# A change to a kernel

A Trainium2 kernel in Tile for eight cores. Each change is traced through the code before it is run; then its result is given, and at the end why.

## The inputs

From the reference program:

~~~python
kernel_name = 'mk_flamingo_gated_d1_seqx_r4_4456f3'
~~~

The reference program's inputs, by name, type and shape, before any split over the cores:

~~~text
x: bfloat16 [32, 112, 512]
ctx_512: bfloat16 [32, 375, 128]
g_xattn: bfloat16 [1]
g_ffn: bfloat16 [1]
L0_xattn_Wq: bfloat16 [2048, 512]
L0_xattn_w_kc_q: bfloat16 [16, 128, 384]
L0_xattn_w_kc_kv: bfloat16 [16, 128, 128]
L0_xattn_W_qr: bfloat16 [16, 384, 64]
L0_xattn_W_kr: bfloat16 [16, 128, 64]
L0_xattn_Wo: bfloat16 [512, 2048]
L0_ffn_w1: bfloat16 [2048, 512]
L0_ffn_w2: bfloat16 [512, 2048]
~~~

## The kernel

This version passes the check below.

~~~python
import contextlib
import numpy as np
import concourse.bass as bass
import concourse.tile as tile
from concourse import mybir
from concourse.libnrt import PhysicalAddress, get_dma_mask_from_physical, logical_to_physical_core_id
BF = mybir.dt.bfloat16
F32 = mybir.dt.float32
F16 = mybir.dt.float16
I16 = mybir.dt.int16
I32 = mybir.dt.int32
AF = mybir.ActivationFunctionType
ALU = mybir.AluOpType
AX = mybir.AxisListType
ALL = [list(range(8))]
C8 = ("core_a", "core_b", "hbm")
B, S, L, D, DC, H, CQ, R = 4, 112, 375, 512, 128, 16, 384, 64
T = B * S
HID = 2048
MAGIC = 1536.0
LAG = 4
SUM_LO, SUM_HI = 1e-25, 1e25
def input_shard_spec():
    return {
        "x": (C8, None, None),
        "ctx_512": (C8, None, None),
        "L0_xattn_Wq": (("core_a", "core_b"), "hbm"),
        "L0_xattn_w_kc_kv": (C8, None, None),
        "L0_xattn_W_qr": (C8, None, None),
        "L0_xattn_W_kr": (C8, None, None),
        "L0_xattn_Wo": (None, C8),
        "L0_ffn_w1": (C8, None),
        "L0_ffn_w2": (C8, None),
    }
def _tables():
    import ml_dtypes
    def rope(length, dim):
        inv = (1.0 / 10000.0 ** (np.arange(0, dim, 2, dtype=np.float32) / np.float32(dim))).astype(np.float32)
        f = np.arange(length, dtype=np.float32)[:, None] * inv[None, :]
        return np.repeat(np.sin(f), 2, -1), np.repeat(np.cos(f), 2, -1)
    sq, cq = rope(S, CQ)
    chunks = [np.arange(0, 128), np.r_[128:192, 320:384], np.arange(192, 320)]
    idx = np.arange(CQ)
    part = (idx + 192) % CQ
    sgn = np.where(idx < 192, 1.0, -1.0)
    sp = sq[:, part] * sgn[None, :]
    cos = np.stack([cq[:, c].T for c in chunks], 1)
    sin = np.stack([sp[:, c].T for c in chunks], 1)
    qt = np.stack([cos, sin], 1).astype(ml_dtypes.bfloat16)
    sk, ck = rope(L, DC)
    sks = sk * np.where(np.arange(DC) < 64, -1.0, 1.0)[None, :]
    kt = np.stack([ck.reshape(125, 3, DC), sks.reshape(125, 3, DC)], 1).astype(ml_dtypes.bfloat16)
    return qt, kt, np.eye(128).astype(ml_dtypes.bfloat16)
def kernel(tc, ins, outs):
    nc = tc.nc
    out = outs[0]
    qt_np, kt_np, id_np = _tables()
    qt_d = nc.inline_tensor(qt_np.reshape(128, -1), name="qrope_tab")
    kt_d = nc.inline_tensor(kt_np.reshape(125, -1), name="krope_tab")
    id_d = nc.inline_tensor(id_np, name="ident_tab")
    PS = bass.MemoryType.PSUM
    pid = nc.sync.partition_id()
    V, A, G, PE = nc.vector, nc.scalar, nc.gpsimd, nc.tensor
    with contextlib.ExitStack() as es:
        const = es.enter_context(tc.tile_pool(name="const", bufs=1))
        pA = es.enter_context(tc.tile_pool(name="psA", bufs=4, space=PS))
        pB = es.enter_context(tc.tile_pool(name="psB", bufs=2, space=PS))
        pC = es.enter_context(tc.tile_pool(name="psC", bufs=2, space=PS))
        def psA(shape, dt=F32):
            return pA.tile(shape, dt, name="pa_t", tag="a")
        def psB(shape, dt=F32):
            return pB.tile(shape, dt, name="pb_t", tag="b")
        def psC(shape, dt=F32):
            return pC.tile(shape, dt, name="pc_t", tag="c")
        exp_ = es.enter_context(tc.tile_pool(name="ex", bufs=3))
        pa_cm = tc.tile_pool(name="pa", bufs=1)
        pa = pa_cm.__enter__()
        pw_cm = tc.tile_pool(name="pwq", bufs=1)
        pwq = pw_cm.__enter__()
        dmy = const.tile([128, 2], F32, name="dmy")
        wz = const.tile([128, 512], BF, name="wz")
        def warm(n, cols=512):
            for _ in range(n):
                PE.matmul(psA([128, 512])[:, 0:cols], wz[:, 0:128], wz[:, 0:cols], start=True, stop=True)
        def ordered(*engines):
            return tc.manual_schedule(engines={getattr(mybir.EngineType, e) for e in engines})
        xt = const.tile([S, B, D], BF, name="xt")
        xv = ins["x"].rearrange("b p d -> p b d")
        nc.sync.dma_start(out=xt[:, 0:2], in_=xv[:, 0:2])
        A.dma_start(out=xt[:, 2:4], in_=xv[:, 2:4])
        wqs = pwq.tile([128, 4, 256], BF, name="wqs", tag="s0")
        A.dma_start(out=wqs[:], in_=ins["L0_xattn_Wq"].rearrange("(h p) d -> p h d", p=128))
        ident = const.tile([128, 128], BF, name="ident")
        nc.sync.dma_start(out=ident[:], in_=id_d[:, :])
        wqr = pa.tile([128, 6, R], BF, name="wqr")
        nc.sync.dma_start(out=wqr[:], in_=ins["L0_xattn_W_qr"].rearrange("h q r -> (h q) r").rearrange("(c p) r -> p c r", p=128))
        wkr = pa.tile([128, 2, R], BF, name="wkr")
        nc.sync.dma_start(out=wkr[:], in_=ins["L0_xattn_W_kr"].rearrange("h d r -> d h r"))
        wkq = [pa.tile([128, 4, CQ], BF, name=f"wkq{i}") for i in range(4)]
        wkqv = ins["L0_xattn_w_kc_q"].rearrange("(a p) k q -> p k a q", p=4)
        wkc = [pa.tile([128, 4, 2, 64], BF, name=f"wkc{i}") for i in range(4)]
        qtab = pa.tile([128, 2, 3, S], BF, name="qtab")
        ctx = pa.tile([125, B, 3, DC], BF, name="ctx")
        ktab = pa.tile([125, 2, 3, DC], BF, name="ktab")
        nc.sync.dma_start(out=wkq[0][:], in_=wkqv[0])
        nc.sync.dma_start(out=qtab[:].rearrange("p a b c -> p (a b c)"), in_=qt_d[:, :])
        nc.sync.dma_start(out=wkq[1][:], in_=wkqv[1])
        gx = const.tile([128, 2], BF, name="gx")
        nc.sync.dma_start(out=gx[:, 0:1], in_=ins["g_xattn"][:].partition_broadcast(128))
        nc.sync.dma_start(out=gx[:, 1:2], in_=ins["g_ffn"][:].partition_broadcast(128))
        late = []
        late.append(nc.sync.dma_start(out=wkq[2][:], in_=wkqv[2]))
        late.append(nc.sync.dma_start(out=wkq[3][:], in_=wkqv[3]))
        late.append(nc.sync.dma_start(out=ctx[:], in_=ins["ctx_512"].rearrange("b (p c) d -> p b c d", p=125)))
        late.append(nc.sync.dma_start(out=ktab[:].rearrange("p a b c -> p (a b c)"), in_=kt_d[:, :]))
        wo = pwq.tile([128, 4, 256], BF, name="wo", tag="s2")
        late.append(nc.sync.dma_start(out=wo[:], in_=ins["L0_xattn_Wo"].rearrange("(c p) k -> p c k", p=128)))
        wkv = pa.tile([128, 2, DC], BF, name="wkv")
        late.append(nc.sync.dma_start(out=wkv[:], in_=ins["L0_xattn_w_kc_kv"].rearrange("h k d -> k h d")))
        mhalf = const.tile([128, 4], F32, name="mhalf")
        ones = const.tile([128, 128], F32, name="ones")
        kvr = const.tile([125, B, 3, 130], BF, name="kvr")
        kvT = const.tile([128, B, 3, 125], BF, name="kvT")
        def gather(dst, src):
            with tc.collective(replica_groups=ALL, shared_outs=[dst], sems=1) as cc:
                (recv,) = cc.sems
                inc = cc.remote_dma_broadcast_einops(dst, src, remote_sem=recv, repeat="R p f -> S p R f")
                cc.wait_inc(recv, inc, acquire=[dst])
        wqT_mine = [pa.tile([128, 256], BF, name=f"wqTm{p}") for p in range(4)]
        wqT = [pa.tile([128, 8, 256], BF, name=f"wqT{p}") for p in range(4)]
        m_mine = pa.tile([128, 2, 3, DC], BF, name="m_mine")
        m_all = pa.tile([128, 8, 2 * 3 * DC], BF, name="m_all")
        m4 = m_all[:].rearrange("p r (a b c) -> p r a b c", a=2, b=3)
        mc = pa.tile([128, 8, 2, DC], BF, name="mc")
        mcv = mc[:].rearrange("p (r t) a c -> p t r a c", t=2)
        m4v = m4.rearrange("p (r t) a b c -> p t r a b c", t=2)
        st1 = pa.tile([S, B, 6], F32, name="st1")
        mv1 = pa.tile([S, B, 2], F32, name="mv1")
        rs1 = pa.tile([S, B], F32, name="rs1")
        xnT = pa.tile([128, 4, T], BF, name="xnT")
        wqrT = pa.tile([64, 2, CQ], BF, name="wqrT")
        wkrT = pa.tile([64, 2, DC], BF, name="wkrT")
        xn = [pa.tile([S, D], BF, name=f"xn{b}") for b in range(B)]
        def ln1(b):
            V.tensor_scalar(xn[b][:], xt[:, b, :], mv1[:, b, 0:1], rs1[:, b:b + 1], ALU.subtract, ALU.mult)
        def ln1_tr(b):
            pt = psC([128, 4, S], BF)
            for c in range(4):
                PE.transpose(pt[:, c, :], xn[b][:, c * 128:(c + 1) * 128], ident[:S, :S])
            (V.tensor_copy if b else A.copy)(xnT[:, :, b * S:(b + 1) * S], pt[:])
        def rstd(b):
            V.bn_aggr(mv1[:, b, :], st1[:, b, :])
            V.bn_aggr(mv1[:, b + 1, :], st1[:, b + 1, :])
            V.tensor_scalar(rs1[:, b:b + 2], mv1[:, b:b + 2, 1], 1e-5, None, ALU.add)
            G.tensor_tensor(rs1[:, b:b + 2], rs1[:, b:b + 2], mhalf[:S, 0:2], ALU.pow)
        def make_m(hh):
            pm = psB([128, 3, DC])
            rhs = wkrT[:, hh, :]
            PE.matmul(pm[:, 0, :], wqrT[:, hh, 0:128], rhs, start=True, stop=True)
            PE.matmul(pm[:, 2, :], wqrT[:, hh, 192:320], rhs, start=True, stop=True)
            for half in range(2):
                o = half * 64
                PE.matmul(pm[o:o + 64, 1, :], wqrT[:, hh, 128 + half * 192:192 + half * 192], rhs, start=True, stop=True)
            return A.copy(m_mine[:, hh, :, :], pm[:])
        def wkc_copy(i):
            G.tensor_copy(wkc[i][:], wkq[i][:].rearrange("p h (a b) -> p h a b", a=2)[:, :, :, 128:192])
        def swap_m(t):
            for half in range(2):
                o = 64 * half
                G.tensor_copy(mcv[o:o + 64, t], m4v[64 - o:128 - o, t, :, :, 1, :])
        srcs = [t[:] for t in wqT_mine] + [m_mine[:].rearrange("p a b c -> p (a b c)")]
        dsts = [t[:] for t in wqT] + [m_all[:]]
        ms = ordered("PE", "Activation", "DVE", "Pool")
        ms.__enter__()
        with tc.collective(replica_groups=ALL, shared_outs=dsts, sems=5) as cc:
            incs = {}
            def send(i):
                incs[i] = cc.remote_dma_broadcast_einops(dsts[i], srcs[i], remote_sem=cc.sems[i], repeat="R p f -> S p R f")
            cc.rebase()
            V.memset(wz[:], 0.0)
            G.memset(mhalf[:], -0.5)
            G.memset(ones[:], 1.0)
            G.memset(kvr[:, :, :, 128:130], 1.0)
            A.activation(dmy[:, 0:1], wz[:, 0:1], AF.Exp)
            warm(8)
            V.bn_stats(st1[:, 0, :], xt[:, 0, :])
            V.bn_stats(st1[:, 1, :], xt[:, 1, :])
            rstd(0)
            for p in range(4):
                pw = psC([128, 2, 128], BF)
                for c in range(2):
                    PE.transpose(pw[:, c, :], wqs[:, p, c * 128:(c + 1) * 128], ident[:])
                A.copy(wqT_mine[p][:], pw[:].rearrange("p a b -> p (a b)"))
            warm(2, 256)
            send(0)
            send(1)
            V.bn_stats(st1[:, 2, :], xt[:, 2, :])
            V.bn_stats(st1[:, 3, :], xt[:, 3, :])
            ln1(0)
            ln1(1)
            rstd(2)
            pq = psB([64, 2, CQ], BF)
            for hh in range(2):
                for c in range(3):
                    PE.transpose(pq[:, hh, c * 128:(c + 1) * 128], wqr[:, 3 * hh + c, :], ident[:])
            A.copy(wqrT[:], pq[:])
            pk = psB([64, 2, DC], BF)
            for hh in range(2):
                PE.transpose(pk[:, hh, :], wkr[:, hh, :], ident[:])
            A.copy(wkrT[:], pk[:])
            ln1_tr(0)
            ln1_tr(1)
            warm(2, 256)
            ln1(2)
            ln1(3)
            make_m(0)
            m_copy = make_m(1)
            ln1_tr(2)
            warm(2, 256)
            ln1_tr(3)
            warm(2, 256)
            send(2)
            wkc_copy(0)
            send(4)
            send(3)
            for i, d in enumerate(dsts):
                cc.wait_inc(cc.sems[i], incs[i], acquire=[d])
        for ins_ in late:
            tc.add_manual_dep(ins_.ins, m_copy.ins.name, mybir.DependencyInfo(mybir.DependencyClass.Sync, mybir.DependencyReason.DATA), reason="gathers first")
        wkc_copy(1)
        swap_m(0)
        swap_m(1)
        wkc_copy(2)
        wkc_copy(3)
        def kv_rope(b):
            t1 = pa.tile([125, 3, DC], BF, name="t1")
            t2 = pa.tile([125, 3, DC], BF, name="t2")
            V.tensor_tensor(t1[:], ctx[:, b], ktab[:, 0], ALU.mult)
            V.tensor_tensor(t2[:, :, 0:64], ctx[:, b, :, 64:128], ktab[:, 1, :, 0:64], ALU.mult)
            V.tensor_tensor(t2[:, :, 64:128], ctx[:, b, :, 0:64], ktab[:, 1, :, 64:128], ALU.mult)
            V.tensor_tensor(kvr[:, b, :, 0:128], t1[:], t2[:], ALU.add)
        def kv_tr(b):
            pt = psB([128, 3, 126], BF)
            for c in range(3):
                PE.transpose(pt[:, c, 0:125], kvr[:, b, c, 0:128], ident[:125, :125])
            A.copy(kvT[:, b], pt[:, :, 0:125])
        v_all = const.tile([128, 8, 2 * D], BF, name="v_all")
        f1_all = const.tile([128, 8, 1024], BF, name="f1_all")
        f2_all = const.tile([128, 8, 1024], BF, name="f2_all")
        woT = pa.tile([128, 2, D], BF, name="woT")
        def prep_v():
            pw = psB([128, 2, D], BF)
            for hh in range(2):
                for c in range(4):
                    PE.transpose(pw[:, hh, c * 128:(c + 1) * 128], wo[:, c, hh * 128:(hh + 1) * 128], ident[:])
            A.copy(woT[:], pw[:])
        def prep_v2():
            v_mine = pa.tile([128, 2, D], BF, name="v_mine")
            for hh in range(2):
                pv = psB([128, D])
                PE.matmul(pv[:], wkv[:, hh, :], woT[:, hh, :], start=True, stop=True)
                A.copy(v_mine[:, hh, :], pv[:])
            gather(v_all[:], v_mine[:].rearrange("p a b -> p (a b)"))
        qkT = const.tile([128, H, T], BF, name="qkT")
        rp_cm = tc.tile_pool(name="rp", bufs=3)
        rp = rp_cm.__enter__()
        qb_t, pc_t, ps_t, qh_t = {}, {}, {}, {}
        def st_q(h):
            p = psB([128, T])
            for c in range(4):
                PE.matmul(p[:], wqT[h % 4][:, 2 * (h // 4) + c // 2, (c % 2) * 128:(c % 2 + 1) * 128], xnT[:, c, :], start=c == 0, stop=c == 3)
            qh = qh_t[h] = rp.tile([128, T], BF, name="qh")
            A.copy(qh[:], p[:])
        def st_qb(h):
            qh = qh_t.pop(h)
            w, wc = wkq[h % 4], wkc[h % 4]
            qb = rp.tile([128, 3, B, S], BF, name="qb")
            for c, lhs in enumerate((w[:, h // 4, 0:128], wc[:, h // 4].rearrange("p a b -> p (a b)"), w[:, h // 4, 192:320])):
                p = psA([128, T])
                PE.matmul(p[:], lhs, qh[:], start=True, stop=True)
                A.copy(qb[:, c].rearrange("p b s -> p (b s)"), p[:])
            pc = pc_t[h] = rp.tile([128, 3, B, S], BF, name="pc", bufs=LAG + 2)
            ps = ps_t[h] = rp.tile([128, 3, B, S], BF, name="ps", bufs=LAG + 2)
            V.tensor_tensor(pc[:], qb[:], qtab[:, 0].unsqueeze(2).to_broadcast([128, 3, B, S]), ALU.mult)
            V.tensor_tensor(ps[:], qb[:], qtab[:, 1].unsqueeze(2).to_broadcast([128, 3, B, S]), ALU.mult)
            V.tensor_tensor(pc[:, 0], pc[:, 0], ps[:, 2], ALU.add)
            V.tensor_tensor(pc[:, 2], pc[:, 2], ps[:, 0], ALU.add)
        def st_qk(h, pos):
            pc, ps = pc_t.pop(h), ps_t.pop(h)
            p = psC([128, T])
            f2 = lambda ap: ap.rearrange("p b s -> p (b s)")
            ops = [(m4[:, h // 2, h % 2, 0, :], pc[:, 0]), (m4[:, h // 2, h % 2, 1, :], pc[:, 1]),
                   (mc[:, h // 2, h % 2, :], ps[:, 1]), (m4[:, h // 2, h % 2, 2, :], pc[:, 2])]
            for i, (w, r) in enumerate(ops):
                PE.matmul(p[:], w, f2(r), start=i == 0, stop=i == 3)
            A.copy(qkT[:, pos, :], p[:])
        ex_t, cn_t = {}, {}
        def at_scores(u):
            b, g = divmod(u, 4)
            ex = ex_t[u] = exp_.tile([125, 3, 448], BF, name="ex")
            for c in range(3):
                p = psA([128, 448])
                PE.matmul(p[:125], kvT[:, b, c, :], qkT[:, 4 * g:4 * g + 4, b * S:(b + 1) * S], start=True, stop=True)
                A.activation(ex[:, c, :], p[:125], AF.Exp)
        tg = const.tile([128, 2], F32, name="tg")
        order = [4 * a + p for p in range(4) for a in range(4)]
        for i in range(H + LAG + 1):
            if i < H:
                st_q(order[i])
            if 0 <= i - 1 < H:
                st_qb(order[i - 1])
            if 0 <= i - 1 - LAG:
                st_qk(order[i - 1 - LAG], i - 1 - LAG)
            if 5 <= i < 9:
                kv_rope(i - 5)
            if 8 <= i < 12:
                kv_tr(i - 8)
            if i == 12:
                prep_v()
            if i == 14:
                prep_v2()
            if i == 12:
                A.activation(tg[:], gx[:], AF.Tanh)
                A.activation(dmy[:, 0:1], ones[:, 0:1], AF.Exp)
            if i >= H + LAG - 1:
                at_scores(i - H - LAG + 1)
        ms.__exit__(None, None, None)
        rp_cm.__exit__(None, None, None)
        pw_cm.__exit__(None, None, None)
        pa_cm.__exit__(None, None, None)
        pc_ = es.enter_context(tc.tile_pool(name="pcl", bufs=1, reuse_waits="tile"))
        wk = es.enter_context(tc.tile_pool(name="wk", bufs=2, reuse_waits="tile"))
        ctxT = pc_.tile([128, H, T], BF, name="ctxT")
        x2 = pc_.tile([S, B, D], F32, name="x2")
        rec = pc_.tile([S, B, H], F32, name="rec")
        st2 = pc_.tile([S, B, 6], F32, name="st2")
        mv2 = pc_.tile([S, B, 2], F32, name="mv2")
        am = pc_.tile([S, B, 4], F32, name="am")
        xqT = pc_.tile([128, 4, T], BF, name="xqT")
        pf_cm = tc.tile_pool(name="pf", bufs=1, reuse_waits="tile")
        pf = pf_cm.__enter__()
        w1 = pf.tile([128, 2, D], BF, name="w1")
        nc.sync.dma_start(out=w1[:], in_=ins["L0_ffn_w1"].rearrange("(c p) d -> p c d", p=128))
        w2 = pf.tile([64, HID], BF, name="w2")
        nc.sync.dma_start(out=w2[:], in_=ins["L0_ffn_w2"][:, :])
        w1q = pf.tile([128, 2, D], BF, name="w1q")
        w2q = pf.tile([64, HID], BF, name="w2q")
        f1_mine = pf.tile([128, 1024], BF, name="f1_mine")
        f2_mine = pf.tile([128, 1024], BF, name="f2_mine")
        def wquant(src, dst, p, n):
            sc = pf.tile([128, 2], F32, name="wsc", bufs=2)
            q16 = pf.tile([128, HID], F16, name="wq16")
            A.activation(q16[:p, :n], src, AF.Abs, accum_out=sc[:p, 0:1])
            V.tensor_scalar(sc[:p, 0:1], sc[:p, 0:1], 1.0 / n, 1e-5, ALU.mult, ALU.max)
            V.reciprocal(sc[:p, 1:2], sc[:p, 0:1])
            V.tensor_scalar(q16[:p, :n], src, sc[:p, 1:2], MAGIC, ALU.mult, ALU.add)
            V.tensor_scalar(q16[:p, :n], q16[:p, :n], MAGIC, 1.0, ALU.subtract, ALU.min)
            V.tensor_scalar(dst, q16[:p, :n], -1.0, sc[:p, 0:1], ALU.max, ALU.mult)
        def prep_f1():
            pw = psB([128, 4, 256], BF)
            for c in range(2):
                for d in range(4):
                    PE.transpose(pw[:, d, c * 128:(c + 1) * 128], w1q[:, c, d * 128:(d + 1) * 128], ident[:])
            A.copy(f1_mine[:], pw[:].rearrange("p a b -> p (a b)"))
            gather(f1_all[:], f1_mine[:])
        def prep_f2():
            pw = psB([128, 16, 64], BF)
            for c in range(16):
                PE.transpose(pw[:, c, :], w2q[:, c * 128:(c + 1) * 128], ident[:64, :64])
            A.copy(f2_mine[:], pw[:].rearrange("p a b -> p (a b)"))
            gather(f2_all[:], f2_mine[:])
        def at_ctx(u):
            b, g = divmod(u, 4)
            ex = ex_t.pop(u)
            cn = cn_t[u] = wk.tile([S, 4, DC], BF, name="cn", bufs=3)
            for j in range(2):
                p = psB([S, 2, 130])
                for hh in range(2):
                    for c in range(3):
                        o = (2 * j + hh) * S
                        PE.matmul(p[:, hh, 0:129], ex[:, c, o:o + S], kvr[:, b, c, 0:129], start=c == 0, stop=c == 2)
                h0 = 4 * g + 2 * j
                r = rec[:, b, h0:h0 + 2].unsqueeze(2)
                V.reciprocal(r, p[:, :, 128:129])
                V.tensor_tensor(cn[:, 2 * j:2 * j + 2, :], p[:, :, 0:128], r.to_broadcast([S, 2, DC]), ALU.mult)
        def at_tr(u):
            b, g = divmod(u, 4)
            cn = cn_t.pop(u)
            pt = psC([128, 4, S], BF)
            for hh in range(4):
                PE.transpose(pt[:, hh, :], cn[:, hh, :], ident[:S, :S])
            V.tensor_copy(ctxT[:, 4 * g:4 * g + 4, b * S:(b + 1) * S], pt[:])
        def outproj(b, h0=0, h1=H):
            po = po_t[b] = psC([S, D]) if h0 == 0 else po_t[b]
            for i in range(h0, h1):
                h = order[i]
                PE.matmul(po[:], ctxT[:, i, b * S:(b + 1) * S], v_all[:, h // 2, (h % 2) * D:(h % 2 + 1) * D], start=i == 0, stop=i == H - 1)
            if h1 == H:
                V.scalar_tensor_tensor(x2[:, b, :], po_t.pop(b)[:], tg[:S, 0:1], xt[:, b, :], ALU.mult, ALU.add)
        def ln2(b):
            ln2_a(b)
            ln2_b(b)
        def ln2_a(b):
            ln2_stats(x2[:, b], st2[:, b], mv2[:, b], am[:, b])
        def ln2_b(b):
            ln2_quant(x2[:, b], mv2[:, b], am[:, b], xq[:, b])
        def ln2_math(xb, st, mv, a, q):
            ln2_stats(xb, st, mv, a)
            ln2_quant(xb, mv, a, q)
        def ln2_stats(xb, st, mv, a):
            V.bn_stats(st, xb)
            V.bn_aggr(mv, st)
            V.tensor_scalar(a[:, 2:3], mv[:, 1:2], 1e-5, None, ALU.add)
            G.tensor_tensor(a[:, 2:3], a[:, 2:3], mhalf[:S, 0:1], ALU.pow)
        def ln2_quant(xb, mv, a, q):
            xc = wk.tile([S, D], F32, name="xc")
            V.tensor_scalar(xc[:], xb, mv[:, 0:1], a[:, 2:3], ALU.subtract, ALU.mult)
            V.tensor_reduce(a[:, 0:1], xc[:], AX.X, ALU.max, apply_absolute_value=True)
            V.tensor_scalar(a[:, 0:1], a[:, 0:1], 1e-5, 1.0 / 127.0, ALU.max, ALU.mult)
            V.reciprocal(a[:, 1:2], a[:, 0:1])
            x16 = wk.tile([S, D], F16, name="x16")
            V.tensor_scalar(x16[:], xc[:], a[:, 1:2], MAGIC, ALU.mult, ALU.add)
            V.tensor_scalar(q, x16[:], MAGIC, a[:, 0:1], ALU.subtract, ALU.mult)
        def ln2_tr(b):
            pt = psB([128, 4, S], BF)
            for c in range(4):
                PE.transpose(pt[:, c, :], xq[:, b, c * 128:(c + 1) * 128], ident[:S, :S])
            A.copy(xqT[:, :, b * S:(b + 1) * S], pt[:])
        N2 = 2 * S
        mm_t, py_t = {}, {}
        def ffn1(hf, c0, c1):
            if hf not in mm_t:
                mm_t[hf] = wk.tile([128, 4, N2], I16, name="mxa")
            mxa = mm_t[hf]
            for cp in range(c0, c1):
                p = psA([128, 2, N2])
                w1v = f1_all[:, cp, :].rearrange("p (d n) -> p d n", d=4)
                for k in range(2):
                    for d in range(4):
                        PE.matmul(p[:, k, :], w1v[:, d, k * 128:(k + 1) * 128], xqT[:, d, hf * N2:(hf + 1) * N2], start=d == 0, stop=d == 3)
                g = gT[:, hf, 2 * cp:2 * cp + 2, :]
                A.activation(g, p[:], AF.Gelu_apprx_tanh)
                if cp % 2 == 1:
                    q = cp // 2
                    ab = mxa[:] if q == 0 else wk.tile([128, 4, N2], I16, name="ab")[:]
                    V.tensor_scalar(ab, gT[:, hf, 4 * q:4 * q + 4, :].bitcast(I16), 0x7FFF, None, ALU.bitwise_and)
                    if q > 0:
                        V.tensor_tensor(mxa[:].bitcast(BF), ab.bitcast(BF), mxa[:].bitcast(BF), ALU.max)
        def hq_max(hf):
            m = mm_t[hf][:].bitcast(BF)
            V.tensor_tensor(m[:, 0:2], m[:, 0:2], m[:, 2:4], ALU.max)
            V.tensor_tensor(m[:, 0], m[:, 0], m[:, 1], ALU.max)
        def hq_scale(hf):
            mxa = mm_t.pop(hf)[:].bitcast(BF)
            pmx = psB([S, 2, 128], BF)
            for j in range(2):
                PE.transpose(pmx[:, j, :], mxa[:, 0, j * S:(j + 1) * S], ident[:])
            hv = hs[:, 2 * hf:2 * hf + 2]
            V.tensor_reduce(hv[:, :, 0:1], pmx[:], AX.X, ALU.max)
            V.tensor_scalar(hv[:, :, 1:2], hv[:, :, 0:1], 1e-5, 1.0 / 127.0, ALU.max, ALU.mult)
            V.reciprocal(hv[:, :, 2:3], hv[:, :, 1:2])
            dg_t[hf] = []
            for j in range(2):
                dg = wk.tile([S, S], F32, name="dg")
                V.tensor_scalar(dg[:], ident[:S, :S], hs[:, 2 * hf + j, 2:3], None, ALU.mult)
                dg_t[hf].append(dg)
            V.tensor_scalar(hv[:, :, 1:2], hv[:, :, 1:2], tg[:S, 1:2], None, ALU.mult)
        def hq_quant(hf):
            pbc = psB([128, N2])
            for j in range(2):
                PE.matmul(pbc[:, j * S:(j + 1) * S], ones[:S, :], dg_t[hf][j][:], start=True, stop=True)
            for q in range(4):
                hq = wk.tile([128, 4, N2], I16, name="hq", bufs=3)
                V.tensor_tensor(hq[:], gT[:, hf, 4 * q:4 * q + 4], pbc[:].unsqueeze(1).to_broadcast([128, 4, N2]), ALU.mult)
                A.copy(hqb[:, hf, 4 * q:4 * q + 4], hq[:])
        def ffn2(i, c0=0, c1=16):
            b, n0, n = pieces[i]
            r0, r1 = n0 // 64, (n0 + n) // 64
            py = py_t[i] = psC([S, 8, 64]) if c0 == 0 else py_t[i]
            hf, o = b // 2, (b % 2) * S
            for c in range(c0, c1):
                PE.matmul(py[:, 0:r1 - r0], hqb[:, hf, c, o:o + S], f2_all[:, r0:r1, c * 64:(c + 1) * 64], start=c == 0, stop=c == 15)
            if c1 == 16:
                V.scalar_tensor_tensor(yp[i][:], py[:, 0:r1 - r0].rearrange("p a b -> p (a b)"), hs[:, b, 1:2], x2[:, b, n0:n0 + n], ALU.mult, ALU.add)
        po_t = {}
        NU = 16
        xq = pc_.tile([S, B, D], BF, name="xq")
        fl = pc_.tile([S, 4], F32, name="fl")
        bad_f = pc_.tile([1, 2], F32, name="bad_f")
        bad = pc_.tile([1, 1], I32, name="bad")
        ms = tc.manual_schedule(engines={mybir.EngineType.PE})
        ms.__enter__()
        for u in range(NU):
            if u + 2 < NU:
                at_scores(u + 2)
            elif u + 2 == NU:
                A.activation(dmy[:S, 1:2], rec[:, 3, 4:5], AF.Gelu_apprx_tanh)
            at_ctx(u)
            if u >= 1:
                at_tr(u - 1)
            if u in (1, 2):
                wquant(w1[:, u - 1, :], w1q[:, u - 1, :], 128, D)
            if u == 4:
                prep_f1()
                wquant(w2[:], w2q[:], 64, HID)
            if u == 10:
                prep_f2()
            if u >= 2 and u < NU - 1:
                b, g = divmod(u - 2, 4)
                outproj(b, 4 * g, 4 * g + 4)
                if g == 3 and b < 2:
                    ln2(b)
            if u in (8, 12):
                ln2_tr(u // 4 - 2)
            if u == 10:
                pf_cm.__exit__(None, None, None)
                ff = es.enter_context(tc.tile_pool(name="ff", bufs=1, reuse_waits="tile"))
                gT = ff.tile([128, 2, 16, 2 * S], BF, name="gT")
                hqb = ff.tile([128, 2, 16, 2 * S], BF, name="hqb")
                hs = ff.tile([S, B, 3], F32, name="hs")
                pieces = [(0, 0, D), (1, 0, D), (2, 0, D), (3, 0, 256), (3, 256, 256)]
                yp = [ff.tile([S, n], BF, name=f"yp{i}") for i, (_, _, n) in enumerate(pieces)]
                yall = [ff.tile([S, 8, n], BF, name=f"yall{i}") for i, (_, _, n) in enumerate(pieces)]
            if u == 12:
                ms2 = ordered("DVE")
                ms2.__enter__()
            if u == NU - 2:
                ln2_a(2)
        ffn1(0, 0, 1)
        outproj(3, 4, 8)
        ln2_b(2)
        ffn1(0, 1, 2)
        outproj(3, 8, 12)
        at_tr(15)
        rv = rec[:].rearrange("p b h -> p (b h)")
        V.tensor_reduce(fl[:, 0:1], rv, AX.X, ALU.max)
        V.tensor_reduce(fl[:, 1:2], rv, AX.X, ALU.min)
        V.tensor_scalar(fl[:, 2:3], fl[:, 0:1], 1.0 / SUM_LO, None, ALU.is_gt)
        V.tensor_scalar(fl[:, 3:4], fl[:, 1:2], 1.0 / SUM_HI, None, ALU.is_lt)
        ffn1(0, 2, 3)
        outproj(3, 12, 16)
        pf_ = psB([128, 2])
        PE.matmul(pf_[0:1, :], ones[:S, 0:1], fl[:, 2:4], start=True, stop=True)
        ln2_a(3)
        V.tensor_copy(bad_f[:], pf_[0:1, :])
        V.tensor_tensor(bad[:], bad_f[:, 0:1], bad_f[:, 1:2], ALU.add)
        ffn1(0, 3, 4)
        ln2_b(3)
        ffn1(0, 4, 6)
        ln2_tr(2)
        ffn1(0, 6, 8)
        ln2_tr(3)
        ms2.__exit__(None, None, None)
        ms.__exit__(None, None, None)
        engines = (mybir.EngineType.PE, mybir.EngineType.DVE, mybir.EngineType.Activation, mybir.EngineType.Pool, mybir.EngineType.SP)
        badv = nc.values_load(bad[0:1, 0:1], engines, min_val=0, max_val=2 * S)
        with tc.If(badv > 0):
            with tc.For_i(0, H) as h:
                for b in range(B):
                    ps_ = psA([128, 3, 125])
                    PE.matmul(ps_[:S], qkT[:, bass.ds(h, 1), b * S:(b + 1) * S].rearrange("p a s -> p (a s)"), kvT[:, b], start=True, stop=True)
                    mx_ = wk.tile([S, 4], F32, name="mx_")
                    V.tensor_reduce(mx_[:, 0:1], ps_[:S].rearrange("p a b -> p (a b)"), AX.X, ALU.max, negate=True)
                    pp = wk.tile([S, 3, 126], BF, name="pp")
                    A.activation(pp[:, :, 0:125], ps_[:S], AF.Exp, bias=mx_[:, 0:1], accum_out=mx_[:, 1:2])
                    V.reciprocal(mx_[:, 2:3], mx_[:, 1:2])
                    V.tensor_scalar(pp[:, :, 0:125], pp[:, :, 0:125], mx_[:, 2:3], None, ALU.mult)
                    pt = psB([128, 3, S], BF)
                    for c in range(3):
                        PE.transpose(pt[:125, c, :], pp[:, c, 0:125], ident[:S, :S])
                    ppT = wk.tile([125, 3, S], BF, name="ppT")
                    V.tensor_copy(ppT[:], pt[:125])
                    px = psB([128, S])
                    for c in range(3):
                        PE.matmul(px[:], kvr[:, b, c, 0:128], ppT[:, c, :], start=c == 0, stop=c == 2)
                    V.tensor_copy(ctxT[:, bass.ds(h, 1), b * S:(b + 1) * S].rearrange("p a s -> p (a s)"), px[:])
            with tc.For_i(0, B) as b:
                one = lambda t: t[:, bass.ds(b, 1)].rearrange("p a n -> p (a n)")
                cv = ctxT[:].rearrange("p h (b s) -> p h b s", b=B)
                po = psC([S, D])
                for i in range(H):
                    h = order[i]
                    PE.matmul(po[:], cv[:, i, bass.ds(b, 1)].rearrange("p a s -> p (a s)"), v_all[:, h // 2, (h % 2) * D:(h % 2 + 1) * D], start=i == 0, stop=i == H - 1)
                xb, stb, mvb, amb, xqb = one(x2), one(st2), one(mv2), one(am), one(xq)
                V.scalar_tensor_tensor(xb, po[:], tg[:S, 0:1], one(xt), ALU.mult, ALU.add)
                ln2_math(xb, stb, mvb, amb, xqb)
                pt = psB([128, 4, S], BF)
                for c in range(4):
                    PE.transpose(pt[:, c, :], xqb[:, c * 128:(c + 1) * 128], ident[:S, :S])
                A.copy(xqT[:].rearrange("p c (b s) -> p c b s", b=B)[:, :, bass.ds(b, 1)].rearrange("p c a s -> p c (a s)"), pt[:])
            mxa = mm_t[0]
            V.memset(mxa[:], 0)
            with tc.For_i(0, 8) as cp:
                w1v = f1_all[:, bass.ds(cp, 1), :].rearrange("p a (d n) -> p (a d) n", d=4)
                g = gT[:, 0].rearrange("p (c k) n -> p c k n", k=2)[:, bass.ds(cp, 1)].rearrange("p a k n -> p (a k) n")
                p = psA([128, 2, N2])
                for k in range(2):
                    for d in range(4):
                        PE.matmul(p[:, k, :], w1v[:, d, k * 128:(k + 1) * 128], xqT[:, d, 0:N2], start=d == 0, stop=d == 3)
                A.activation(g, p[:], AF.Gelu_apprx_tanh)
                ab = wk.tile([128, 4, N2], I16, name="ab")
                V.tensor_scalar(ab[:, 0:2], g.bitcast(I16), 0x7FFF, None, ALU.bitwise_and)
                V.tensor_tensor(mxa[:, 0:2].bitcast(BF), ab[:, 0:2].bitcast(BF), mxa[:, 0:2].bitcast(BF), ALU.max)
        dg_t = {}
        with ordered("PE", "DVE"):
            hq_max(0)
            ffn1(1, 0, 3)
            hq_scale(0)
            ffn1(1, 3, 5)
            hq_quant(0)
            ffn1(1, 5, 8)
            hq_max(1)
            ffn2(0, 0, 13)
            hq_scale(1)
            ffn2(0, 13, 16)
            ffn2(1, 0, 6)
            hq_quant(1)
            ffn2(1, 6, 16)
            for i in range(2, len(pieces)):
                ffn2(i)
        with tc.collective(replica_groups=ALL, shared_outs=[t[:] for t in yall], sems=len(pieces)) as cc:
            for arm in tc.SwitchCoreId([mybir.EngineType.Pool], n=128):
                rank = arm.logical % 8
                phys = [logical_to_physical_core_id(arm.logical - rank + r, arm.node_id_4, trn_type="TRN2") for r in range(8)]
                dst = PhysicalAddress.from_phys(phys[0])
                if rank:
                    for i in range(len(pieces)):
                        cc.remote_dma(yall[i][:, rank, :], yp[i][:], remote_sem=cc.sems[i], pid=dst.pnc, routing_id=dst.rid,
                                      dma_engine_mask=get_dma_mask_from_physical(phys[rank], phys[0]))
                else:
                    cc.wait_entry_barrier(synchronizes=[])
                    for i in range(len(pieces)):
                        inc = sum(bin(get_dma_mask_from_physical(phys[r], phys[0])).count("1") for r in range(1, 8))
                        cc.wait_inc(cc.sems[i], inc, acquire=[yall[i][:]])
        with tc.If(pid == 0):
            ov = out.rearrange("(r b) p d -> b p r d", b=B)
            for i, (b, n0, n) in enumerate(pieces):
                nc.sync.dma_start(out=ov[b][:, 0, n0:n0 + n], in_=yp[i][:])
                nc.sync.dma_start(out=ov[b][:, 1:8, n0:n0 + n], in_=yall[i][:, 1:8, :])
~~~

## The check

Each version is built for the chip and then run in the instruction-level simulator with its race detector on. The run must end, and the outputs must be finite and agree with the reference within bounds. A version can fail by a data race, a semaphore race, a deadlock, NaN or inf, wrong values, a read of memory that it has not written, or a refusal by the build. The simulator fills memory that was never written with NaN and refuses most reads of bytes that still belong to an earlier tile. Tile gives a tile its slot at its first write; tiles of one tag take their slots in the order in which the code first writes them, while other ready work may be reordered; a deadlock over slots is found when the kernel is built. The race detector takes semaphore waits and drains, with what follows from them, as order. Queue order serves between TensorE's matmuls and transposes, except in the row-tile case below; on another engine it does not order a compute instruction's write after an earlier compute instruction's read, whatever the distance. It also counts as data races, when nothing orders them, two engines on one PSUM bank and 32-partition quadrant, reads included; two matmuls from different row tiles of one tiling mode into one bank and quadrant; and two Pool instructions in which different Q7 cores both read or both write the same 16 partitions, the cores being counted from each operand's start partition. A wait on an engine's compute instruction covers its earlier compute instructions. Most reads of SBUF or PSUM bytes last written under another tensor's name are refused, padding included.

## Change 1, to the kernel above

~~~diff
--- before.py
+++ after.py
@@ -401,25 +401,24 @@
             ln2_a(b)
             ln2_b(b)
         def ln2_a(b):
-            ln2_stats(x2[:, b], st2[:, b], mv2[:, b], am[:, b])
+            xc = xc_t[b] = wk.tile([S, D], F32, name="xc")
+            ln2_stats(x2[:, b], st2[:, b], mv2[:, b], am[:, b], xc[:])
         def ln2_b(b):
-            ln2_quant(x2[:, b], mv2[:, b], am[:, b], xq[:, b])
-        def ln2_math(xb, st, mv, a, q):
-            ln2_stats(xb, st, mv, a)
-            ln2_quant(xb, mv, a, q)
-        def ln2_stats(xb, st, mv, a):
+            ln2_quant(xc_t.pop(b)[:], am[:, b], xq[:, b])
+        def ln2_stats(xb, st, mv, a, xc):
             V.bn_stats(st, xb)
             V.bn_aggr(mv, st)
             V.tensor_scalar(a[:, 2:3], mv[:, 1:2], 1e-5, None, ALU.add)
             G.tensor_tensor(a[:, 2:3], a[:, 2:3], mhalf[:S, 0:1], ALU.pow)
-        def ln2_quant(xb, mv, a, q):
-            xc = wk.tile([S, D], F32, name="xc")
-            V.tensor_scalar(xc[:], xb, mv[:, 0:1], a[:, 2:3], ALU.subtract, ALU.mult)
-            V.tensor_reduce(a[:, 0:1], xc[:], AX.X, ALU.max, apply_absolute_value=True)
+            V.tensor_scalar(xc, xb, mv[:, 0:1], None, ALU.subtract)
+            V.tensor_reduce(a[:, 0:1], xc, AX.X, ALU.max, apply_absolute_value=True)
+        def ln2_quant(xc, a, q):
+            V.tensor_tensor(a[:, 0:1], a[:, 0:1], a[:, 2:3], ALU.mult)
             V.tensor_scalar(a[:, 0:1], a[:, 0:1], 1e-5, 1.0 / 127.0, ALU.max, ALU.mult)
             V.reciprocal(a[:, 1:2], a[:, 0:1])
+            V.tensor_tensor(a[:, 1:2], a[:, 1:2], a[:, 2:3], ALU.mult)
             x16 = wk.tile([S, D], F16, name="x16")
-            V.tensor_scalar(x16[:], xc[:], a[:, 1:2], MAGIC, ALU.mult, ALU.add)
+            V.tensor_scalar(x16[:], xc, a[:, 1:2], MAGIC, ALU.mult, ALU.add)
             V.tensor_scalar(q, x16[:], MAGIC, a[:, 0:1], ALU.subtract, ALU.mult)
         def ln2_tr(b):
             pt = psB([128, 4, S], BF)
@@ -428,24 +427,27 @@
             A.copy(xqT[:, :, b * S:(b + 1) * S], pt[:])
         N2 = 2 * S
         mm_t, py_t = {}, {}
-        def ffn1(hf, c0, c1):
+        def ffn1_mm(hf, cp, p):
+            w1v = f1_all[:, cp, :].rearrange("p (d n) -> p d n", d=4)
+            for k in range(2):
+                for d in range(4):
+                    PE.matmul(p[:, k, :], w1v[:, d, k * 128:(k + 1) * 128], xqT[:, d, hf * N2:(hf + 1) * N2], start=d == 0, stop=d == 3)
+        def ffn1_act(hf, cp, p):
             if hf not in mm_t:
                 mm_t[hf] = wk.tile([128, 4, N2], I16, name="mxa")
             mxa = mm_t[hf]
+            A.activation(gT[:, hf, 2 * cp:2 * cp + 2, :], p[:], AF.Gelu_apprx_tanh)
+            if cp % 2 == 1:
+                q = cp // 2
+                ab = mxa[:] if q == 0 else wk.tile([128, 4, N2], I16, name="ab")[:]
+                V.tensor_scalar(ab, gT[:, hf, 4 * q:4 * q + 4, :].bitcast(I16), 0x7FFF, None, ALU.bitwise_and)
+                if q > 0:
+                    V.tensor_tensor(mxa[:].bitcast(BF), ab.bitcast(BF), mxa[:].bitcast(BF), ALU.max)
+        def ffn1(hf, c0, c1):
             for cp in range(c0, c1):
                 p = psA([128, 2, N2])
-                w1v = f1_all[:, cp, :].rearrange("p (d n) -> p d n", d=4)
-                for k in range(2):
-                    for d in range(4):
-                        PE.matmul(p[:, k, :], w1v[:, d, k * 128:(k + 1) * 128], xqT[:, d, hf * N2:(hf + 1) * N2], start=d == 0, stop=d == 3)
-                g = gT[:, hf, 2 * cp:2 * cp + 2, :]
-                A.activation(g, p[:], AF.Gelu_apprx_tanh)
-                if cp % 2 == 1:
-                    q = cp // 2
-                    ab = mxa[:] if q == 0 else wk.tile([128, 4, N2], I16, name="ab")[:]
-                    V.tensor_scalar(ab, gT[:, hf, 4 * q:4 * q + 4, :].bitcast(I16), 0x7FFF, None, ALU.bitwise_and)
-                    if q > 0:
-                        V.tensor_tensor(mxa[:].bitcast(BF), ab.bitcast(BF), mxa[:].bitcast(BF), ALU.max)
+                ffn1_mm(hf, cp, p)
+                ffn1_act(hf, cp, p)
         def hq_max(hf):
             m = mm_t[hf][:].bitcast(BF)
             V.tensor_tensor(m[:, 0:2], m[:, 0:2], m[:, 2:4], ALU.max)
@@ -482,7 +484,7 @@
                 PE.matmul(py[:, 0:r1 - r0], hqb[:, hf, c, o:o + S], f2_all[:, r0:r1, c * 64:(c + 1) * 64], start=c == 0, stop=c == 15)
             if c1 == 16:
                 V.scalar_tensor_tensor(yp[i][:], py[:, 0:r1 - r0].rearrange("p a b -> p (a b)"), hs[:, b, 1:2], x2[:, b, n0:n0 + n], ALU.mult, ALU.add)
-        po_t = {}
+        po_t, xc_t = {}, {}
         NU = 16
         xq = pc_.tile([S, B, D], BF, name="xq")
         fl = pc_.tile([S, 4], F32, name="fl")
@@ -526,10 +528,8 @@
                 ms2.__enter__()
             if u == NU - 2:
                 ln2_a(2)
-        ffn1(0, 0, 1)
         outproj(3, 4, 8)
         ln2_b(2)
-        ffn1(0, 1, 2)
         outproj(3, 8, 12)
         at_tr(15)
         rv = rec[:].rearrange("p b h -> p (b h)")
@@ -537,19 +537,22 @@
         V.tensor_reduce(fl[:, 1:2], rv, AX.X, ALU.min)
         V.tensor_scalar(fl[:, 2:3], fl[:, 0:1], 1.0 / SUM_LO, None, ALU.is_gt)
         V.tensor_scalar(fl[:, 3:4], fl[:, 1:2], 1.0 / SUM_HI, None, ALU.is_lt)
-        ffn1(0, 2, 3)
+        ffn1(0, 0, 1)
         outproj(3, 12, 16)
         pf_ = psB([128, 2])
         PE.matmul(pf_[0:1, :], ones[:S, 0:1], fl[:, 2:4], start=True, stop=True)
         ln2_a(3)
         V.tensor_copy(bad_f[:], pf_[0:1, :])
         V.tensor_tensor(bad[:], bad_f[:, 0:1], bad_f[:, 1:2], ALU.add)
-        ffn1(0, 3, 4)
+        ffn1(0, 1, 2)
         ln2_b(3)
+        ffn1(0, 2, 4)
+        ln2_tr(2)
         ffn1(0, 4, 6)
-        ln2_tr(2)
-        ffn1(0, 6, 8)
         ln2_tr(3)
+        p67 = {cp: psA([128, 2, N2]) for cp in (6, 7)}
+        for cp in (6, 7):
+            ffn1_mm(0, cp, p67[cp])
         ms2.__exit__(None, None, None)
         ms.__exit__(None, None, None)
         engines = (mybir.EngineType.PE, mybir.EngineType.DVE, mybir.EngineType.Activation, mybir.EngineType.Pool, mybir.EngineType.SP)
@@ -583,14 +586,16 @@
                     PE.matmul(po[:], cv[:, i, bass.ds(b, 1)].rearrange("p a s -> p (a s)"), v_all[:, h // 2, (h % 2) * D:(h % 2 + 1) * D], start=i == 0, stop=i == H - 1)
                 xb, stb, mvb, amb, xqb = one(x2), one(st2), one(mv2), one(am), one(xq)
                 V.scalar_tensor_tensor(xb, po[:], tg[:S, 0:1], one(xt), ALU.mult, ALU.add)
-                ln2_math(xb, stb, mvb, amb, xqb)
+                xc = wk.tile([S, D], F32, name="xc")
+                ln2_stats(xb, stb, mvb, amb, xc[:])
+                ln2_quant(xc[:], amb, xqb)
                 pt = psB([128, 4, S], BF)
                 for c in range(4):
                     PE.transpose(pt[:, c, :], xqb[:, c * 128:(c + 1) * 128], ident[:S, :S])
                 A.copy(xqT[:].rearrange("p c (b s) -> p c b s", b=B)[:, :, bass.ds(b, 1)].rearrange("p c a s -> p c (a s)"), pt[:])
             mxa = mm_t[0]
             V.memset(mxa[:], 0)
-            with tc.For_i(0, 8) as cp:
+            with tc.For_i(0, 6) as cp:
                 w1v = f1_all[:, bass.ds(cp, 1), :].rearrange("p a (d n) -> p (a d) n", d=4)
                 g = gT[:, 0].rearrange("p (c k) n -> p c k n", k=2)[:, bass.ds(cp, 1)].rearrange("p a k n -> p (a k) n")
                 p = psA([128, 2, N2])
@@ -601,8 +606,12 @@
                 ab = wk.tile([128, 4, N2], I16, name="ab")
                 V.tensor_scalar(ab[:, 0:2], g.bitcast(I16), 0x7FFF, None, ALU.bitwise_and)
                 V.tensor_tensor(mxa[:, 0:2].bitcast(BF), ab[:, 0:2].bitcast(BF), mxa[:, 0:2].bitcast(BF), ALU.max)
+            for cp in (6, 7):
+                ffn1_mm(0, cp, p67[cp])
         dg_t = {}
         with ordered("PE", "DVE"):
+            for cp in (6, 7):
+                ffn1_act(0, cp, p67[cp])
             hq_max(0)
             ffn1(1, 0, 3)
             hq_scale(0)
~~~

### Trace

1. Hunks in order.
 - ln2 helpers: the `xc` tile (tag of pool `wk`, bufs=2, [112,512] F32) moves from `ln2_quant` to `ln2_a`. `ln2_stats` now subtracts the mean and takes the absmax into `am` column 0. `ln2_quant` multiplies columns 0 and 1 by column 2.
 - `ffn1` is split into `ffn1_mm` (PE, one psA bank) and `ffn1_act` (Gelu, mask, max on `mxa`).
 - `xc_t` dict added.
 - Tail reordered: the `ffn1(0, ...)` pieces move later, `ln2_tr(2)` and `ln2_tr(3)` move relative to them, and pieces 6 and 7 become matmuls into `p67`, two psA tiles.
 - In the `If`: `xc` is allocated per trip, the chunk loop is cut from 8 to 6, and `ffn1_mm` for 6 and 7 is repeated into `p67`.
 - After the `If`: `ffn1_act(0, 6 and 7)` precedes `hq_max(0)`.

2. Arithmetic of the new quantiser. Before, xc=(x-m)*r, a0=max(absmax(xc),1e-5)/127, x16=xc/a0+MAGIC. Now xc=x-m, a0=absmax(xc), then `V.tensor_tensor(a[:, 0:1], a[:, 0:1], a[:, 2:3], ALU.mult)` gives absmax*r. Since r>0 this equals the old absmax up to rounding. After the clamp and 1/127, a1=1/a0, then a1*r, so xc*a1=(x-m)*r/a0. The last line still uses a0 as the dequantising scale. The product stays within about ±127, so F16 plus 1536 keeps its integer rounding. Rounding differences may flip a rare code only. Closed.

3. Who writes column 2 before it is read? `G.tensor_tensor(a[:, 2:3], ...)` by Pool in `ln2_stats`; the first reader is the first line of `ln2_quant`. Tile tracks that cross-engine read and emits the wait. Between them DVE writes column 0 through the reduce while Pool rewrites column 2: different bytes, and neither reads the other's. The in-place multiplies name the same element in and out, [112,1] SBUF with both inputs from partition 0, so both start in one quadrant and the Vector hang condition is not formed. `V.tensor_scalar(xc, xb, mv[:, 0:1], None, ALU.subtract)` takes a pointer scalar at partition 0, as the `dg` line does. Legal.

4. Slots of `xc`. `ln2(0)` and `ln2(1)` come at u=5 and u=9, each opened and finished at once. `ln2_a(2)` at u=14 opens the third tile; `ln2_b(2)` closes it before `ln2_a(3)` opens the fourth, and `ln2_b(3)` closes that. At most one is open in code order, against two slots. DVE is in code order from u=12, so no later `xc` write can stand ahead of the read that frees its slot. Inside the `If`, all four are consumed, and each trip's tile is consumed in that trip by `ln2_quant(xc[:], amb, xqb)`. No extra slot bytes arise.

5. Tail dependences. At u=14 `outproj(3, 0, 4)` takes a psC slot, held until `outproj(3, 12, 16)`. The other psC slot serves `at_tr(14)` at u=15 and `at_tr(15)`. Both evacuations are DVE copies: the first stands before `outproj(3, 4, 8)`, the second before the `fl` reductions. `ln2_tr(2)` now follows `ffn1(0, 2, 4)`. `ln2_tr(3)` needs `ln2_b(3)`, which stands on DVE after the mask of cp=1; that mask needs the Gelu of cp=1, whose matmuls on PE precede `ffn1(0, 2, 4)`. PE order: cp0, outproj, pf_, cp1, cp2, cp3, tr2, cp4, cp5, tr3, cp6, cp7. DVE order: fl, x2, stats 3, bad, mask cp1, quant 3, mask cp3, mask cp5. Every DVE entry waits on an earlier PE entry or a Gelu that needs only PE. No cycle.

6. Are operands ready for hf=0? The columns read are `xqT[:, d, 0:224]`, written by `ln2_tr(0)` and `ln2_tr(1)` at u=8 and u=12. `f1_all` comes from the gather at u=4. Both precede. `gT` is first written by the Gelu of cp=0, after the `ff` pool opened at u=10.

7. PSUM slots with `p67` held. psA has 4 banks; one tile of [128,2,224] F32 is 1792 bytes, one bank of 2048. After cp0 to cp5, released by Gelu on ACT, cp6 and cp7 hold two. In the `If`, `ps_` and then `p` need one at a time, and two remain. Does something in the `If` have to wait for the release of `p67`, which comes only after the `If`? With two banks free, no: `ps_` is freed by the reduce and the Exp of its trip, `p` by its Gelu. After the `If`, `ffn1(1, 0, 3)` writes three tiles; the third may need a bank of `p67`, released by `A.activation(gT[:, 0, 12:14])`. That Gelu needs only matmuls already done, and ACT is not in the manual order there. No deadlock.

8. The repeated matmuls. When bad=0, `p67` holds the results made before the `If`. When bad>0, `xqT` has been rewritten, and `ffn1_mm(0, cp, p67[cp])` writes both banks again with `start=d == 0` for each k. The Trainium skill on PSUM says the first matmul of a group clears the bank's bits but not its data; k=0 is complete before k=1 starts, so its sums survive, and the second pass overwrites all 448 columns. PE to PE writes of one bank are in queue order at the full row tile. The ACT read after the `If` needs the wait to hold on both arms; other values cross the same way (`xqT` written by ACT inside, read by PE in `ffn1(1, ...)`; `gT` written by ACT, read by DVE), and Tile makes the semaphores. Closed by those dependences.

9. Coverage of the maximum. Straight path: cp1 masks gT 0..3 into `mxa` (q=0), cp3 gives q=1, cp5 gives q=2, and after the `If` cp7 gives q=3 over gT 12..15, after both Gelus. In the repair path: memset 0, trips 0..5 fold gT 0..11 into rows 0:2, rows 2:4 stay 0, then cp7 folds gT 12..15 over all four rows. `hq_max(0)` comes next in DVE order. All sixteen chunks are covered. In the straight path `mxa` is first written at cp1 by the mask, before any max reads it.

10. The tile `mxa` of hf=1 is first written in `ffn1(1, 0, 3)`, second slot of two. The `ab` tiles are at most one live each and consumed by the next DVE line. Is the same-bank ACT read of `p67` against PE a collision? The next write to that bank is another tile, which waits for the release. Closed.

11. `ffn1_act` for cp 6 and 7 writes `gT[:, 0, 12:16]`; `hq_quant(0)` reads them later through Tile dependences. Index 2*7:16 is in bounds of 16.

12. Weighing. No count, slot or formula fails. The riskiest access is the Gelu that reads `p67` after the conditional rewrite; it is closed by the matmuls before and in the `If` filling the same columns, with two psA banks left for the loops. The remaining doubt is how the builder carries two PSUM tiles through the `If` and its loops. The forecast is a pass.

Verdict before the run: it passes the check (chance of passing: 85 in 100).

### Result

The version deadlocked.

~~~text
concourse.bass_interp.DeadlockException: Deadlock detected!
Tile pa_t_1810 (needed by I-1798, BassTileLoopBlock from kernel.py::561) is waiting for a slot of tag 'a' of pool 'psA' (bufs=4); only 2 of that tag's slots are held (by pa_t_1763, pa_t_1764), but this control-flow block can't start until as many are free as its body uses.
If the tiles on a line above must be live at the same time, raise bufs= for their tag or give some of them another tag.
Core 0 deadlocked waiting for tile slot pa_t_1810 (space=PSUM, bytes=262144, tag=Some("a_psA_100")) in instruction I-1798
Core 0, ins I-1886, BassTileLoopBlock from kernel.py::580 deadlocked waiting for instruction I-1847, InstTensorCopy from kernel.py::579 to complete in instruction I-1886
Core 0, ins I-1886, BassTileLoopBlock from kernel.py::580 deadlocked waiting for instruction I-1885, InstTensorCopy from kernel.py::579 to complete in instruction I-1886
Core 0, ins I-1886, BassTileLoopBlock from kernel.py::580 deadlocked waiting for instruction I-1800, BassTileBranchHintPlaceholder from kernel.py::561 to start in instruction I-1886
Core 0, ins I-1886, BassTileLoopBlock from kernel.py::580 deadlocked waiting for instruction I-1882, InstMatmult from kernel.py::578 to start in instruction I-1886
Core 0, ins I-1886, BassTileLoopBlock from kernel.py::580 deadlocked waiting for instruction I-1801, BassTileBranchHintPlaceholder from kernel.py::561 to start in instruction I-1886
Core 0, ins I-1886, BassTileLoopBlock from kernel.py::580 deadlocked waiting for instruction I-1799, BassTileBranchHintPlaceholder from /o
~~~

## Trying a fix

The message says that the loop block at line 561 cannot start: `p67` holds two of the four slots of tag 'a' (pa_t_1763, pa_t_1764), and the block wants as many free as its body uses. Counting back from the copy at 579 and the second loop at 580, line 561 is `with tc.For_i(0, H) as h:`. Its Python loop over `b` calls `ps_ = psA([128, 3, 125])` four times, so the body uses four slots; two are free. The `p67` lines set this off, since their Gelus come after the `If`. Step 7 counted one live tile per trip. The last line is cut. The body must need at most two slots. One `ps_` tile serving all four `b` does that and keeps both `p67` tiles across the `If`. The chunk loop takes only one.

~~~diff
--- before.py
+++ after.py
@@ -560,6 +560,6 @@
         with tc.If(badv > 0):
             with tc.For_i(0, H) as h:
+                ps_ = psA([128, 3, 125])
                 for b in range(B):
-                    ps_ = psA([128, 3, 125])
                     PE.matmul(ps_[:S], qkT[:, bass.ds(h, 1), b * S:(b + 1) * S].rearrange("p a s -> p (a s)"), kvT[:, b], start=True, stop=True)
                     mx_ = wk.tile([S, 4], F32, name="mx_")
~~~

The body of the first loop now uses one slot of psA against two free, and the chunk loop also one; even their sum fits. Each rewrite of `ps_` waits, by Tile's dependences, for the reduce and the Exp of the previous `b`, neither of which needs that later matmul. No bytes are added. The remaining risk is a fault hidden so far: `p67` is written in the `If` and read after it, and its banks are reused in the second half. Chance of passing: 85 in 100.

The patched version passed the check.

The run confirms that the build goes through and the check passes once the first loop's body names one psA tile; the patched version was not run on a chip. It does not show how the block's four calls were counted, only that one tile fits beside `p67`. The patch cures the fault for the check and keeps the change whole. It gives up the overlap between one `b` and the next over four banks in the repair loop. Running both Gelus of `p67` before the `If` would be another place, at the price of the deferral; the repair would then have to compute chunks 6 and 7 and their maximum itself, as the chunk loop over 8 did, instead of rewriting `p67`.

## Why change 1 failed

The deciding rule comes from the message: a control-flow block none of whose tiles holds a slot yet, like the first loop here, has to find free, before it starts, as many slots as its body uses, up to `bufs`. Tiles that stay live from before the block to after it leave fewer of them, and no trip of the loop can give those back. Before the change every psA tile made ahead of the `If` had its last use ahead of it too, so all four slots came free there.

On a chip. The build stops while the instructions are being ordered, so no program exists and nothing reaches a chip.

The trace in hindsight. Step 7 went wrong: "In the `If`, `ps_` and then `p` need one at a time, and two remain." It assumed that tiles inside a loop block take and release slots as straight-line code does, and it did not count the psA tiles that one unrolled loop body names. Step 7's own question, whether anything in the `If` waits for the release of `p67`, was the right one and was answered "no" on that assumption; step 12 then rested on it: two psA banks are indeed left for the loops, but "No count, slot or formula fails" is false, since the first loop's body names four. The patched version makes the count of one at a time true for the block as well.

Step 5's lists also leave out entries: `outproj(3, 4, 8)`, `outproj(3, 8, 12)` and `at_tr(15)` on PE, and the copy of `at_tr(15)` and `ln2_b(2)` on DVE. Its sentence on what every DVE entry waits for also leaves out Pool's `pow`, which `ln2_b(3)` needs. Nothing turns on them.

To carry over. When a change keeps pool tiles live across an `If` or `For_i`, count, for each inner block none of whose tiles holds a slot yet, the tiles of that tag in its unrolled body, up to `bufs`, against the slots left free; such a block must have its slots before it starts, even when its tiles are used one after another.
